# A change to a kernel

A Trainium2 kernel in Tile for eight cores. Each change is traced through the code before it is run; then its result is given, and at the end why.

## The inputs

From the reference program:

~~~python
kernel_name = 'mk_vit_tower_cls_d1_tok_img512_r4_51b2c3'
~~~

The reference program's inputs, by name, type and shape, before any split over the cores:

~~~text
x: bfloat16 [64, 3, 96, 96]
cls_tok: bfloat16 [1, 1, 128]
L0_tok_w: bfloat16 [128, 768]
L0_tok_b: bfloat16 [128]
L0_attn_Wq: bfloat16 [128, 128]
L0_attn_Wk: bfloat16 [128, 128]
L0_attn_Wv: bfloat16 [128, 128]
L0_attn_Wb: bfloat16 [8, 128]
L0_attn_mixing: bfloat16 [8, 128]
L0_attn_Wd: bfloat16 [128, 128]
L0_attn_bd: bfloat16 [128]
L0_ffn_g1: bfloat16 [128, 8]
L0_ffn_g2: bfloat16 [8, 128, 8]
L0_ffn_W1: bfloat16 [8, 8, 128, 256]
L0_ffn_b1: bfloat16 [8, 8, 256]
L0_ffn_W2: bfloat16 [8, 8, 256, 128]
L0_ffn_b2: bfloat16 [8, 8, 128]
~~~

## The kernel

This version passes the check below.

~~~python
import numpy as np
import concourse.bass as bass
import concourse.tile as tile
import ml_dtypes
from concourse import mybir
from concourse.dve_ops import TENSOR_MUL_SAT
from concourse.kernels.custom_comms.mesh import tile_mesh_allgather_device
BF = mybir.dt.bfloat16
F32 = mybir.dt.float32
F16 = mybir.dt.float16
I32 = mybir.dt.int32
ENG = mybir.EngineType
ALU = mybir.AluOpType
ACTF = mybir.ActivationFunctionType
X = mybir.AxisListType.X
L = 37
NB = 8
T = NB * L
TP = 100
NT = 3
NTOK = TP * NT
BIG = 3.0e38
LAG = 2
AHEAD = 3
SB = 16.0
def input_shard_spec():
    return {"x": (("core_a", "core_b", "hbm"), None, None, None)}
def kernel(tc: tile.TileContext, ins: dict, outs: list) -> None:
    nc = tc.nc
    out = outs[0]
    x = ins["x"]
    consts = np.zeros((128, 128), np.float32)
    consts[:, :128] = np.eye(128)
    ind = np.zeros((2, NTOK), np.float32)
    for t in range(T):
        ind[1 if t % L == 0 else 0, t] = 1.0
    consts_d = nc.inline_tensor(consts.astype(ml_dtypes.bfloat16), name="consts_tab")
    uc = np.ones((128, 3 * TP), np.float32)
    uc[:TP, :TP] = np.triu(np.ones((TP, TP)), 1) - 1000.0 * np.eye(TP)
    io = np.zeros((128, 304), np.float32)
    io[:, 0:300] = np.arange(300)[None, :] - 1000.0
    for t in range(NT):
        io[:, 300 + t] = np.arange(128) + 128 * t - 1000.0
    uc_d = nc.inline_tensor(uc.astype(ml_dtypes.bfloat16), name="uc_tab")
    io_d = nc.inline_tensor(io.astype(np.float16), name="io_tab")
    ind_d = nc.inline_tensor(ind.astype(ml_dtypes.bfloat16), name="ind_tab")
    from contextlib import ExitStack
    with ExitStack() as es:
        wp = es.enter_context(tc.sbuf_pool(name="wp", bufs=1))
        front = ExitStack()
        dp = es.enter_context(tc.tile_pool(name="dp", bufs=1, space=bass.MemoryType.DRAM))
        ph = es.enter_context(tc.psum_pool(name="ph", bufs=1))
        vp = es.enter_context(tc.sbuf_pool(name="vp", bufs=1))
        sp = front.enter_context(tc.sbuf_pool(name="sp", bufs=1))
        pp = es.enter_context(tc.psum_pool(name="pp", bufs=1))
        def bank(shape, dtype, name):
            return pp.tile(shape, dtype, name=name, tag="w", bufs=6)
        xs = sp.tile([96, 3, 768], BF, name="xs")
        xv = x.rearrange("b c (k r) w -> c b k (r w)", r=8)
        tokw = sp.tile([128, 768], BF, name="tokw")
        wqk = sp.tile([128, 2, 128], BF, name="wqk")
        wvd_in = sp.tile([128, 2, 128], BF, name="wvd_in")
        nc.scalar.dma_start(out=tokw[:], in_=ins["L0_tok_w"][:, :])
        for c in range(3):
            eng = (nc.sync, nc.scalar, nc.sync)[c]
            for b0 in range(0, 8, 8):
                eng.dma_start(out=xs[:, c, :], in_=xv[c])
        idb = wp.tile([128, 128], BF, name="idb")
        nc.gpsimd.dma_start(out=idb[:], in_=consts_d[:, :])
        bw = sp.tile([64, 2, 256], BF, name="bw")
        nc.gpsimd.dma_start(out=bw[:, 0, :], in_=ins["L0_ffn_b1"].rearrange("g e h -> (g e) h"))
        nc.gpsimd.dma_start(out=bw[:, 1, :], in_=ins["L0_ffn_W1"].rearrange("g e d h -> (g e) d h")[:, 127, :])
        mw = sp.tile([16, 128], BF, name="mw")
        nc.gpsimd.dma_start(out=mw[0:8], in_=ins["L0_attn_mixing"][:, :])
        nc.gpsimd.dma_start(out=mw[8:16], in_=ins["L0_attn_Wb"][:, :])
        indt = sp.tile([2, NTOK], BF, name="indt")
        nc.gpsimd.dma_start(out=indt[:], in_=ind_d[:, :])
        bc2 = sp.tile([2, 128], BF, name="bc2")
        nc.gpsimd.dma_start(out=bc2[0:1], in_=ins["L0_tok_b"][None, :])
        nc.gpsimd.dma_start(out=bc2[1:2], in_=ins["cls_tok"][0])
        nc.sync.dma_start(out=wqk[:, 0, :], in_=ins["L0_attn_Wq"][:, :])
        nc.sync.dma_start(out=wqk[:, 1, :], in_=ins["L0_attn_Wk"][:, :])
        nc.scalar.dma_start(out=wvd_in[:, 0, :], in_=ins["L0_attn_Wv"][:, :])
        nc.scalar.dma_start(out=wvd_in[:, 1, :], in_=ins["L0_attn_Wd"][:, :])
        bd = sp.tile([1, 128], BF, name="bd")
        nc.sync.dma_start(out=bd[:], in_=ins["L0_attn_bd"][None, :])
        gt = sp.tile([128, 72], F32, name="gt")
        gtb = sp.tile([128, 72], BF, name="gtb")
        nc.sync.dma_start(out=gtb[:, 0:8], in_=ins["L0_ffn_g1"][:, :])
        nc.sync.dma_start(out=gtb[:, 8:72].rearrange("d (g e) -> d g e", g=8), in_=ins["L0_ffn_g2"].rearrange("g d e -> d g e"))
        b2n = wp.tile([64, 128], BF, name="b2n")
        nc.sync.dma_start(out=b2n[:], in_=ins["L0_ffn_b2"].rearrange("g e h -> (g e) h"))
        uct = wp.tile([128, 3 * TP], BF, name="uct")
        nc.sync.dma_start(out=uct[:], in_=uc_d[:, :])
        iot = wp.tile([128, 304], F16, name="iot")
        nc.sync.dma_start(out=iot[:], in_=io_d[:, :])
        w1s, w2s = [], []
        for g in range(8):
            w1s.append(wp.tile([128, 8, 256], BF, name=f"w1_{g}"))
            w2s.append(wp.tile([128, 8, 2, 128], BF, name=f"w2_{g}"))
        nc.scalar.preload_act_table_set("natural_log_exp_and_others")
        ones = sp.tile([1, 128], BF, name="ones")
        nc.vector.memset(ones[:], 1.0)
        epst = sp.tile([128, 1], F32, name="epst")
        nc.vector.memset(epst[:], 1e-5)
        pT = sp.tile([128, 6, 3 * 128], BF, name="pT")
        nc.vector.memset(pT[:, :, 0:T].rearrange("p k (b l) -> p k b l", l=L)[:, :, :, 0], 0.0)
        nc.vector.memset(pT[:, :, T:], 0.0)
        onesE = sp.tile([128, 2, 2, 16], BF, name="onesE")
        nc.vector.memset(onesE[:], 0.0)
        nc.vector.memset(onesE[:, 0, 0, :], 1.0)
        nc.vector.memset(onesE[:, 1, 1, :], 1.0)
        xnT = sp.tile([128, 7 * L + 64 + 1], BF, name="xnT")
        nc.vector.memset(xnT[:, NTOK:], 0.0)
        AT = sp.tile([128, NB * 8 * L + 32], BF, name="AT")
        nc.vector.memset(AT[:, NB * 8 * L:], 0.0)
        ctxT = sp.tile([128, NTOK], BF, name="ctxT")
        nc.vector.memset(ctxT[:, T:], 0.0)
        vm = sp.tile([128, 2, 4, 4, 2, 16], BF, name="vm")
        nc.vector.memset(vm[:], 0.0)
        mine = wp.tile([128, NT, 128], BF, name="mine")
        every = wp.tile([128, 8, NT * 128], BF, name="every")
        nc.vector.memset(mine[:], 0.0)
        for g in range(2):
            nc.gpsimd.memset(w1s[g][:, 0, 0:1], 0.0)
        vrow = sp.tile([64, 256], BF, name="vrow")
        vra = sp.tile([64, 256], F32, name="vra")
        nc.gpsimd.tensor_scalar(vra[:], bw[:, 0, :], 1.0 / SB, None, op0=ALU.mult)
        nc.gpsimd.tensor_tensor(vrow[:], vra[:], bw[:, 1, :], op=ALU.subtract)
        vd = dp.tile([64, 256], BF, name="vd")
        nc.gpsimd.dma_start(out=vd[:], in_=vrow[:])
        for g in range(2, 8):
            nc.gpsimd.tensor_copy(w1s[g][0:64, 0, 0:1], vrow[:, 0:1])
        for g in range(8):
            nc.gpsimd.tensor_copy(w2s[g][0:64, 0, 0, 0:1], vrow[:, 0:1])
        def ztile(shape, dtype, name, val=0.0):
            t = wp.tile(shape, dtype, name=name)
            flat = t[:].rearrange("p " + " ".join("abc"[:len(shape) - 1]) + " -> p (" + " ".join("abc"[:len(shape) - 1]) + ")") if len(shape) > 2 else t[:]
            nc.gpsimd.memset(flat.bitcast(F32) if dtype == BF else flat, val)
            return t
        selg = ztile([128, NT, 8], BF, "selg")
        cg = ztile([128, NT, 192], BF, "cg")
        xb = ztile([128, NT, 128], BF, "xb")
        posP = ztile([128, NT, 8], F32, "posP", 5000.0)
        vbs = {}
        def load1(g):
            nc.sync.dma_start(out=w1s[g][:], in_=ins["L0_ffn_W1"][g].rearrange("e d h -> d e h"))
        def loadv(g):
            vbs[g] = vp.tile([128, 8, 256], BF, name="vb", tag="vb", bufs=3)
            nc.sync.dma_start(out=vbs[g][:], in_=vd[g * 8:(g + 1) * 8, :].partition_broadcast(128))
            nc.gpsimd.tensor_tensor(w1s[g][:], w1s[g][:], vbs[g][:], op=ALU.add)
        def load2(g):
            nc.sync.dma_start(out=w2s[g][:], in_=ins["L0_ffn_W2"][g].rearrange("e (p j) d -> p e j d", j=2))
        load1(0)
        load1(1)
        loadv(0)
        loadv(1)
        XgT = ztile([128, 8, NTOK], BF, "XgT")
        cTs = ztile([128, 8, NTOK], BF, "cTs")
        load1(2)
        load2(0)
        loadv(2)
        Ysb = ztile([128, 8, 384], BF, "Ysb")
        for g in range(3, 8):
            load1(g)
            loadv(g)
            load2(g - 2)
        load2(6)
        load2(7)
        DTb = ztile([128, 3, NT, 328], BF, "DTb")
        idf = sp.tile([128, 128], F32, name="idf")
        nid = sp.tile([100, 100], BF, name="nid")
        nc.vector.tensor_copy(idf[:], idb[:])
        nc.vector.tensor_scalar(nid[:], idb[0:100, 0:100], -1.0, None, op0=ALU.mult)
        pw = bank([128, 6, 128], BF, "pw")
        for k in range(6):
            nc.tensor.transpose(pw[:, k, :], tokw[:, k * 128:(k + 1) * 128], idb[:])
        wT = sp.tile([128, 6, 128], BF, name="wT")
        nc.scalar.copy(wT[:], pw[:])
        xr = sp.tile([96, 3, 6, 8, 16], BF, name="xr")
        for c in range(3):
            nc.vector.tensor_copy(xr[:, c], xs[:, c].rearrange("p (i w j) -> p w i j", i=8, w=6))
            pt = bank([128, 6, 96], BF, f"pt{c}")
            for w in range(6):
                nc.tensor.transpose(pt[:, w, :], xr[:, c, w].rearrange("p i j -> p (i j)"), idb[0:96, 0:96])
            ptv = pt.rearrange("p w (b k s) -> p s b k w", b=8, s=2)
            for s in range(2):
                for bh in range(2):
                    bs = slice(bh * 4, bh * 4 + 4)
                    dst = pT[:, c * 2 + s, bh * 4 * L:(bh * 4 + 4) * L].rearrange("p (b l) -> p b l", l=L)[:, :, 1:37].rearrange("p b (k w) -> p b k w", w=6)
                    if s == 0:
                        nc.vector.tensor_copy(dst, ptv[:, s, bs])
                    else:
                        nc.scalar.copy(dst, ptv[:, s, bs])
        h_ps = ph.tile([128, NT, 128], F32, name="h_ps", tag="h", bufs=1)
        first = True
        for k in range(6):
            for j in range(NT):
                nc.tensor.matmul(h_ps[:, j, :], lhsT=pT[:, k, j:384:NT], rhs=wT[:, k, :], start=first, stop=False, skip_group_check=True)
                first = False
        for j in range(NT):
            nc.tensor.matmul(h_ps[0:TP, j, :], lhsT=indt[:, j::NT], rhs=bc2[:], start=False, stop=True, skip_group_check=True)
        pm = bank([128, 16], BF, "pm")
        nc.tensor.transpose(pm[:], mw[:], idb[0:16, 0:16])
        mwT = sp.tile([128, 16], F32, name="mwT")
        nc.vector.tensor_scalar(mwT[:], pm[:], 0.25, None, op0=ALU.mult)
        wkm = sp.tile([128, 8, 128], BF, name="wkm")
        for h in range(8):
            nc.vector.tensor_scalar(wkm[:, h, :], wqk[:, 1, :], mwT[:, h:h + 1], None, op0=ALU.mult)
        M = sp.tile([128, 8, 128], BF, name="M")
        pMs = []
        for i in range(2):
            pM = bank([128, 4, 128], F32, f"pM{i}")
            nc.tensor.matmul(pM[:], lhsT=wqk[:, 0, :], rhs=wkm[:, i * 4:(i + 1) * 4, :], start=True, stop=True)
            pMs.append(pM)
        wvd = sp.tile([128, 2, 128], BF, name="wvd")
        pv = bank([128, 2, 128], BF, "pv")
        nc.tensor.transpose(pv[:, 0, :], wvd_in[:, 0, :], idb[:])
        nc.tensor.transpose(pv[:, 1, :], wvd_in[:, 1, :], idb[:])
        po = tc.keep_in_program_order
        def norm_stats(src, name, pin):
            st = wp.tile([TP, NT, 6], F32, name=name + "st")
            mv = wp.tile([TP, NT, 2], F32, name=name + "mv")
            lv = wp.tile([TP, NT], F32, name=name + "lv")
            rs = wp.tile([TP, NT], F32, name=name + "rs")
            for j in range(NT):
                pin(nc.vector.bn_stats(st[:, j, :], src[0:TP, j, :]))
                pin(nc.vector.bn_aggr(mv[:, j, :], st[:, j, :]))
            pin(nc.scalar.activation(lv[:], mv[:, :, 1], ACTF.Ln, bias=epst[0:TP, :]))
            pin(nc.scalar.activation(rs[:], lv[:], ACTF.Exp, scale=-0.5))
            return mv, rs
        xn = sp.tile([TP, NT, 128], BF, name="xn")
        mv1, rs1 = norm_stats(h_ps, "l1", lambda i: i)
        for i in range(2):
            tc.keep_in_program_order(nc.scalar.copy(M[:, i * 4:(i + 1) * 4, :], pMs[i][:]))
        tc.keep_in_program_order(nc.scalar.copy(wvd[:], pv[:]))
        for j in range(NT):
            nc.vector.tensor_scalar(xn[:, j, :], h_ps[0:TP, j, :], mv1[:, j, 0:1], rs1[:, j:j + 1], op0=ALU.subtract, op1=ALU.mult)
        pxt = bank([128, NT, TP], BF, "pxt")
        for j in range(NT):
            nc.tensor.transpose(pxt[:, j, :], xn[:, j, :], idb[0:TP, 0:TP])
        nc.vector.tensor_copy(xnT[:, 0:NTOK].rearrange("p (t j) -> p j t", j=NT), pxt[:])
        ATv = AT[:, 0:NB * 8 * L].rearrange("p (b h l) -> p b h l", b=NB, h=8)
        for h in range(8):
            pA = bank([128, T], F32, f"pA{h}")
            nc.tensor.matmul(pA[:], lhsT=M[:, h, :], rhs=xnT[:, 0:T], start=True, stop=True)
            pAv = pA.rearrange("p (b l) -> p b l", b=NB)
            if h % 2 == 0:
                nc.vector.tensor_scalar(ATv[:, :, h, :], pAv, mwT[:, 8 + h:9 + h], None, op0=ALU.add)
            else:
                nc.scalar.activation(ATv[:, :, h, :], pAv, ACTF.Identity, bias=mwT[:, 8 + h:9 + h])
        for j in range(NT):
            nc.tensor.matmul(h_ps[0:TP, j, :], lhsT=ones[:, 0:TP], rhs=bd[:], start=False, stop=False, skip_group_check=True)
        cen = sp.tile([128, 128], F32, name="cen")
        nc.vector.tensor_scalar(cen[:], idf[:], -1.0 / 128, None, op0=ALU.add)
        nc.vector.tensor_copy(gt[:], gtb[:])
        pgc = bank([128, 72], F32, "pgc")
        nc.tensor.matmul(pgc[:], lhsT=cen[:], rhs=gt[:], start=True, stop=True)
        gc = sp.tile([128, 72], F32, name="gc")
        nc.scalar.copy(gc[:], pgc[:])
        pvv = bank([128, 4, 128], F32, "pvv")
        for b in range(8):
            o = 64 * (b % 2)
            nc.tensor.matmul(pvv[o:o + 64, b // 2, :], lhsT=xnT[:, b * L:b * L + 64], rhs=wvd[:, 0, :], start=True, stop=True, tile_position=(0, o))
        mxs, PTs = [], []
        pSs, pSTs = [], []
        for i in range(4):
            pS = bank([128, 6, L], F32, f"pS{i}")
            for q in range(6):
                b, ch = 2 * i + q // 3, q % 3
                o = b * 8 * L + ch * 100
                nc.tensor.matmul(pS[:, q, :], lhsT=AT[:, o:o + 128], rhs=xnT[:, b * L:(b + 1) * L], start=True, stop=True)
            mx = sp.tile([100, 6], BF, name=f"mx{i}")
            nc.vector.tensor_reduce(mx[:], pS[0:100], axis=X, op=ALU.max)
            mxs.append(mx)
        pvw = pvv.rearrange("p i (h two c) -> p i h two c", two=2, c=16)
        nc.scalar.copy(vm[:, 0, :, :, 0, :], pvw[:, :, :, 0, :])
        nc.scalar.copy(vm[:, 1, :, :, 1, :], pvw[:, :, :, 1, :])
        pCD = [pp.tile([128, 2, 4, L], F32, name="pCD0", tag="y", bufs=1), bank([128, 2, 4, L], F32, "pCD1")]
        for i in range(4):
            pST = bank([128, 8 * L], F32, f"pST{i}")
            for u in range(2):
                b, o = 2 * i + u, 64 * u
                nc.tensor.matmul(pST[o:o + 64, :], lhsT=xnT[:, b * L:b * L + 64], rhs=AT[:, b * 8 * L:(b + 1) * 8 * L], start=True, stop=False, tile_position=(0, o), skip_group_check=True)
            for u in range(2):
                o = 64 * u
                for ch in range(3):
                    n = 100 if ch < 2 else 96
                    nc.tensor.matmul(pST[o:o + 64, ch * 100:ch * 100 + n], lhsT=mxs[i][:, u * 3 + ch:u * 3 + ch + 1].to_broadcast([100, 64]), rhs=nid[:, 0:n], start=False, stop=ch == 2, tile_position=(0, o), skip_group_check=True)
            if i % 2 == 0:
                PTs.append(sp.tile([128, 2, 8, L], BF, name=f"PT{i}"))
            nc.scalar.activation(PTs[i // 2][:, i % 2], pST.rearrange("p (h l) -> p h l", h=8), ACTF.Exp)
        def head_sums(which, i, n):
            for hq in range(4):
                for par in range(2):
                    for u in range(2):
                        o = 64 * u
                        lt = (vm[o:o + L, par, i, hq] if which == 0 else onesE[o:o + L, par]).rearrange("p a c -> p (a c)")
                        nc.tensor.matmul(pCD[u][32 * hq:32 * hq + 32, which, i:i + n, :], lhsT=lt, rhs=PTs[i // 2][o:o + L, i % 2:i % 2 + n, 2 * hq + par, :],
                                         start=par == 0, stop=par == 1, tile_position=(o, 32 * hq), skip_group_check=True)
        for i in range(0, 4, 2):
            head_sums(0, i, 1)
            head_sums(1, i, 2)
            head_sums(0, i + 1, 1)
        ctv = ctxT[:, 0:T].rearrange("p (i u l) -> p u i l", u=2, l=L)
        for u in range(2):
            rD = sp.tile([128, 4, L], F32, name=f"rD{u}")
            lD = sp.tile([128, 4, L], F32, name=f"lD{u}")
            nc.scalar.activation(lD[:], pCD[u][:, 1], ACTF.Ln)
            nc.scalar.activation(rD[:], lD[:], ACTF.Exp, scale=-1.0)
            nc.vector.tensor_tensor(ctv[:, u], pCD[u][:, 0], rD[:], op=ALU.mult)
        for j in range(NT):
            nc.tensor.matmul(h_ps[0:TP, j, :], lhsT=ctxT[:, j:NTOK:NT], rhs=wvd[:, 1, :], start=False, stop=True, skip_group_check=True)
        hS = [wp.tile([TP, 128], F32, name=f"hS{j}") for j in range(NT)]
        xfT = [wp.tile([128, TP], F32, name=f"xfT{j}") for j in range(NT)]
        pxf = [bank([128, TP], F32, f"pxf{j}") for j in range(NT)]
        for j in range(NT):
            po(nc.scalar.copy(hS[j][:], h_ps[0:TP, j, :]))
        for j in range(NT):
            po(nc.tensor.transpose(pxf[j][:], hS[j][:], idf[0:TP, 0:TP]))
        pl = bank([TP, NT, 72], F32, "pl")
        for j in range(NT):
            po((nc.scalar.copy if j == 1 else nc.vector.tensor_copy)(xfT[j][:], pxf[j][:]))
            po(nc.tensor.matmul(pl[:, j, :], lhsT=xfT[j][:], rhs=gc[:], start=True, stop=True))
        st2, mv2 = wp.tile([TP, NT, 6], F32, name="st2"), wp.tile([TP, NT, 2], F32, name="mv2")
        lv2, rs2 = wp.tile([TP, NT], F32, name="lv2"), wp.tile([TP, NT], F32, name="rs2")
        mx8 = wp.tile([TP, NT, 8], F32, name="mx8")
        def stats(j):
            po(nc.vector.bn_stats(st2[:, j, :], hS[j][:]))
            po(nc.vector.bn_aggr(mv2[:, j, :], st2[:, j, :]))
        stats(0)
        stats(1)
        for j in range(NT):
            po(nc.vector.max(mx8[:, j, :], pl[:, j, 0:8]))
        po(nc.vector.tensor_tensor(selg[0:TP], pl[:, :, 0:8], mx8[:, :, 1:2].to_broadcast([TP, NT, 8]), op=ALU.is_ge))
        stats(2)
        po(nc.scalar.activation(lv2[:], mv2[:, :, 1], ACTF.Ln, bias=epst[0:TP, :]))
        po(nc.scalar.activation(rs2[:], lv2[:], ACTF.Exp, scale=-0.5))
        plv = pl.rearrange("p j (r e) -> p j r e", e=8)
        def rt(name, R, last=8):
            return wp.tile([TP, NT, R, last] if last else [TP, NT, R], F32, name=name)
        cntI = wp.tile([1, 4, 8], I32, name="cntI")
        cntF = wp.tile([1, 3, 8], F32, name="cntF")
        ppos = bank([TP, 4, 8], F32, "ppos")
        def slots():
            po(nc.tensor.matmul(ppos[:, 0:3, :], lhsT=uct[0:TP, 0:TP], rhs=selg[0:TP], start=True, stop=False, skip_group_check=True))
            for i in range(NT):
                po(nc.tensor.matmul(ppos[:, i + 1:4, :], lhsT=uct[0:TP, TP:2 * TP], rhs=selg[0:TP, i:i + 1, :].to_broadcast([TP, 3 - i, 8]), start=False, stop=i == 2, skip_group_check=True))
        def slots_out():
            po(nc.vector.tensor_copy(posP[0:TP], ppos[:, 0:3, :]))
            po(nc.vector.tensor_scalar(cntI[:, 1], ppos[0:1, 3, :], 48.0, None, op0=ALU.max))
        slots2 = [lambda t=t: po(nc.vector.tensor_scalar(cntF[:, t], cntI[:, 1], 128.0 * (t + 1), None, op0=ALU.is_gt)) for t in range(2)] + [
            lambda: po(nc.vector.tensor_scalar(cntI[:, 2:4], cntF[:, 0:2], 124.0, 4.0, op0=ALU.mult, op1=ALU.add)),
            lambda: po(nc.vector.tensor_tensor(cntF[:, 2], cntF[:, 0], cntF[:, 1], op=ALU.add)),
            lambda: po(nc.vector.tensor_scalar(cntI[:, 0], cntF[:, 2], 128.0, 128.0, op0=ALU.mult, op1=ALU.add))]
        why = "computed as max(count, 48) with a count of at most 300, as 4 or 128, or as 128, 256 or 384"
        regs = {}
        used = {}
        def pin_new(start):
            ins = nc.cur_bb.bb.instructions
            new = [i for i in ins[start:]]
            last = {}
            for i in ins[:start]:
                last[i.engine] = i
            for i in new:
                p = last.get(i.engine)
                if p is not None:
                    tc.add_manual_dep(i, p.name, mybir.DependencyInfo(mybir.DependencyClass.NoSync, mybir.DependencyReason.DATA), reason="program order")
                last[i.engine] = i
        def load_regs(engs, row, keys, lo, hi, why):
            n = len(keys)
            start = len(nc.cur_bb.bb.instructions)
            for eng, e in engs:
                _, vals = nc.values_load_multi_w_load_instructions(cntI[0:1, row:row + n, :].rearrange("p r g -> p (r g)"), engines=[eng], min_val=lo, max_val=hi, skip_runtime_bounds_check_because=why)
                base = used.get(eng, 0)
                used[eng] = base + 8 * n
                for q in range(2 * n):
                    rs = [e.shape_register(base + q * 4 + i) for i in range(4)]
                    e.move_shape(rs, [[(1, vals[q * 4 + i])] for i in range(4)])
                    for i in range(4):
                        regs[eng, keys[q // 2], (q % 2) * 4 + i] = rs[i]
            pin_new(start)
        def rP(ap, g):
            return ap.shape_from_register(regs[ENG.PE, "n", g])
        def rA(ap, g, key="n"):
            return ap.shape_from_register(regs[ENG.Activation, key, g])
        def rV(ap, g, key="n"):
            return ap.shape_from_register(regs[ENG.DVE, key, g])
        pb = wp.tile([128, 8, NTOK], F16, name="pb")
        D = wp.tile([128, 8, NT, NTOK], BF, name="D")
        def onehot(g):
            for j in range(NT):
                po(nc.vector.tensor_scalar(rV(D[:, g, j, :], g), rV(iot[:, 0:NTOK], g), posP[:, j, g:g + 1], None, op0=ALU.is_equal))
        def dispatch(g, alloc):
            px = alloc([128, NTOK], F32, "px")
            for j in range(NT):
                po(nc.tensor.matmul(rP(px[:], g), lhsT=xb[:, j, :], rhs=rP(D[:, g, j, :], g), start=j == 0, stop=j == NT - 1))
            po(nc.scalar.activation(rA(XgT[:, g, :], g), rA(px[:], g), ACTF.Copy))
        def slot_gates(g, alloc):
            pg = alloc([128, NTOK], F32, "pg")
            for j in range(NT):
                po(nc.tensor.matmul(rP(pg[:], g), lhsT=cg[:, j, 8 * g:8 * g + 128], rhs=rP(D[:, g, j, :], g), start=j == 0, stop=j == NT - 1))
            po(nc.scalar.activation(rA(cTs[0:8, g, :], g), rA(pg[0:8, :], g), ACTF.Copy))
        def posbc_mm(g, alloc):
            pq = alloc([128, NTOK], F32, "pq")
            for j in range(NT):
                po(nc.tensor.matmul(pq[:, j * TP:NTOK], lhsT=selg[:, j, g:g + 1].to_broadcast([128, 128]), rhs=uct[:, 0:NTOK - j * TP], start=j == 0, stop=j == NT - 1, skip_group_check=True))
            return lambda: po(nc.scalar.copy(pb[:, g, :], pq[:]))
        def posbc(g, alloc):
            posbc_mm(g, alloc)()
        tt, V, A = nc.vector.tensor_tensor, nc.vector, nc.scalar
        def bc8(ap, R):
            return ap.unsqueeze(3).to_broadcast([TP, NT, R, 8])
        class Level2:
            def __init__(self, r0, r1, nm):
                self.r0, self.R = r0, r1 - r0
                R = self.R
                self.lg = plv[:, :, r0:r1, :]
                self.m1, self.m2, self.den, self.rden, self.c1 = (rt(q + nm, R, 0) for q in ("m1", "m2", "den", "rden", "c1"))
                self.lz, self.ez, self.t2, self.sel, self.cu = (rt(q + nm, R) for q in ("lz", "ez", "t2", "sel", "cu"))
            def peak(self):
                po(V.tensor_reduce(self.m1[:], self.lg, axis=X, op=ALU.max))
            def diff(self):
                po(tt(self.lz[:], self.lg, bc8(self.m1[:], self.R), op=ALU.subtract))
            def exps(self):
                for j in range(NT):
                    po(A.activation(self.ez[:, j], self.lz[:, j], ACTF.Exp, scale=rs2[:, j:j + 1]))
            def tail(self):
                R, r = self.R, self.r0 - 1
                return [
                    lambda: po(V.scalar_tensor_tensor(self.t2[:], self.lz[:], 0.0, self.ez[:], op0=ALU.is_lt, op1=ALU.mult)),
                    lambda: po(V.tensor_reduce(self.m2[:], self.t2[:], axis=X, op=ALU.max)),
                    lambda: po(tt(self.sel[:], self.ez[:], bc8(self.m2[:], R), op=ALU.is_ge)),
                    lambda: po(V.tensor_scalar(self.den[:], self.m2[:], 1.0, None, op0=ALU.add)),
                    lambda: po(tt(self.cu[:], self.sel[:], self.ez[:], op=ALU.mult)),
                    lambda: po(V.reciprocal(self.rden[:], self.den[:])),
                    lambda: po(tt(self.c1[:], w1g[:, :, r:r + R], self.rden[:], op=ALU.mult)),
                    lambda: po(tt(cg[0:TP, :, 8 * r:8 * (r + R)].rearrange("p j (g e) -> p j g e", e=8), self.cu[:], bc8(self.c1[:], R), op=ALU.mult)),
                ]
        w1g = wp.tile([TP, NT, 8], F32, name="w1g")
        lza, ezA, cuA = (wp.tile([TP, NT, 8], F32, name=q) for q in ("lza", "ezA", "cuA"))
        denA, rdenA, nmr = (wp.tile([TP, NT], F32, name=q) for q in ("denA", "rdenA", "nmr"))
        g3 = [TP, NT, 8]
        slots()
        B0, B1, B2 = Level2(1, 3, "b"), Level2(3, 5, "c"), Level2(5, 9, "d")
        B0.peak()
        po(tt(lza[:], pl[:, :, 0:8], mx8[:, :, 0:1].to_broadcast(g3), op=ALU.subtract))
        B0.diff()
        B0.exps()
        slots_out()
        po(tt(lza[:], lza[:], rs2.unsqueeze(2).to_broadcast(g3), op=ALU.mult))
        po(V.scalar_tensor_tensor(nmr[:], mv2[:, :, 0], -1.0, rs2[:], op0=ALU.mult, op1=ALU.mult))
        po(A.activation(ezA[:], lza[:], ACTF.Exp))
        plS = rt("plS", 6)
        po(A.copy(plS[:], plv[:, :, 3:9, :]))
        B1.lg, B2.lg = plS[:, :, 0:2], plS[:, :, 2:6]
        load_regs(((ENG.Activation, nc.scalar),), 1, ["n"], 4, 384, why)
        for j in range(NT):
            po(A.activation(xb[0:TP, j, :], h_ps[0:TP, j, :], ACTF.Identity, scale=rs2[:, j:j + 1], bias=nmr[:, j:j + 1]))
        for j in range(NT):
            po(V.tensor_scalar(D[:, 0, j, :], iot[:, 0:NTOK], posP[:, j, 0:1], None, op0=ALU.is_equal))
        cps = [posbc_mm(0, lambda sh, dt, nm: pp.tile(sh, dt, name=nm, tag="y", bufs=1))] + [posbc_mm(i, bank) for i in range(1, 5)]
        tA = [
            lambda: po(tt(cuA[:], selg[0:TP], ezA[:], op=ALU.mult)),
            lambda: po(V.tensor_reduce(denA[:], cuA[:], axis=X, op=ALU.add)),
            lambda: po(V.reciprocal(rdenA[:], denA[:])),
            lambda: po(tt(w1g[:], cuA[:], rdenA.unsqueeze(2).to_broadcast(g3), op=ALU.mult)),
        ]
        tB = B0.tail()
        def fix():
            po(V.tensor_scalar(xb[0:TP, :, 127], xb[0:TP, :, 127], SB, None, op0=ALU.add))
        for f in (slots2[0], tA[0], tB[0], slots2[1], tA[1], tB[1], tA[2], slots2[2], tB[2], tA[3], tB[3], slots2[3], tB[4], fix, tB[5], slots2[4], tB[6], tB[7]):
            f()
        load_regs(((ENG.PE, nc.tensor),), 1, ["n"], 4, 384, why)
        cps[0]()
        dispatch(0, bank)
        cps[1]()
        load_regs(((ENG.DVE, nc.vector),), 0, ["y", "n"], 4, 384, why)
        slot_gates(0, bank)
        load_regs(((ENG.PE, nc.tensor),), 2, ["t1", "t2"], 4, 384, why)
        onehot(1)
        onehot(2)
        cps[2]()
        dispatch(1, bank)
        slot_gates(1, bank)
        for c in cps[3:]:
            c()
        front.close()
        hp = es.enter_context(tc.sbuf_pool(name="hp", bufs=1))
        misc = side = bank
        iof = wp.tile([128, NT], F32, name="iof")
        nc.vector.tensor_copy(iof[:], iot[:, 300:303])
        Xes, hs, ys, DTs = {}, {}, {}, {}
        Yts = [wp.tile([128, NT, 128], BF, name=f"Yt{i}") for i in range(2)]
        for t in Yts:
            nc.gpsimd.memset(t.rearrange("p t d -> p (t d)").bitcast(F32), 0.0)
        def gate(k):
            g, e = k // 8, k % 8
            if e == 0:
                Xes[g] = hp.tile([128, 8, NTOK], BF, name="Xe", tag="Xe", bufs=2)
            pc = misc([128, NTOK], F32, "pc")
            po(nc.tensor.matmul(rP(pc[:], g), lhsT=idb[:, e:e + 1].to_broadcast([128, 128]), rhs=rP(cTs[:, g, :], g), start=True, stop=True))
            po(nc.vector.custom_op(TENSOR_MUL_SAT, out=rV(Xes[g][:, e, :], g), in0=rV(pc[:], g), in1=rV(XgT[:, g, :], g), s0=BIG, s1=-BIG))
        def layer1(k):
            g, e = k // 8, k % 8
            w1v = w1s[g].rearrange("d e (p j) -> d e j p", j=2)
            h = hs[k] = hp.tile([128, 2, NTOK], BF, name="h", tag="h", bufs=5)
            for j in range(2):
                z = misc([128, NTOK], F32, "z")
                po(nc.tensor.matmul(rP(z[:], g), lhsT=w1v[:, e, j, :], rhs=rP(Xes[g][:, e, :], g), start=True, stop=True))
                po(nc.scalar.activation(rA(h[:, j, :], g), rA(z[:], g), ACTF.Relu))
        def layer2(k):
            g, e = k // 8, k % 8
            if e == 0:
                ys[g] = pp.tile([128, NTOK], F32, name="yg", tag="y", bufs=1)
            h = hs.pop(k)
            for j in range(2):
                po(nc.tensor.matmul(rP(ys[g][:], g), lhsT=w2s[g][:, e, j, :], rhs=rP(h[:, j, 0:NTOK], g), start=e == 0 and j == 0, stop=e == 7 and j == 1, skip_group_check=True))
            if e == 7:
                po(nc.scalar.activation(rA(Ysb[:, g, 0:NTOK], g), rA(ys[g][:], g), ACTF.Copy))
        def onehot_t(g):
            DT = DTs[g] = DTb[:, g % 3]
            for t in range(NT):
                po(nc.vector.tensor_scalar(DT[:, t, 0:NTOK], pb[:, g, :], iof[:, t:t + 1], None, op0=ALU.is_equal))
        def flip(g):
            pY = side([128, NT, 128], BF, "pY")
            for t in range(NT):
                po(nc.tensor.transpose(pY[:, t, :], Ysb[:, g, t * 128:(t + 1) * 128], idb[:]))
            po(nc.vector.tensor_copy(rV(Yts[g % 2].rearrange("p t d -> p (t d)"), g, "y"), rV(pY.rearrange("p t d -> p (t d)"), g, "y")))
        def combine(g):
            for t in range(NT):
                for j in range(NT):
                    lhsT = DTs[g][:, t, j * TP:j * TP + 128]
                    o, r = h_ps[:, j, :], Yts[g % 2][:, t, :]
                    if t > 0:
                        rg = regs[ENG.PE, f"t{t}", g]
                        o, r = o.shape_from_register(rg), r.shape_from_register(rg)
                    po(nc.tensor.matmul(o, lhsT=lhsT, rhs=r, start=False, stop=True, skip_group_check=True))
        def bias2():
            pcT = side([64, NT, TP], BF, "pcT")
            for j in range(NT):
                po(nc.tensor.transpose(pcT[:, j, :], cg[0:TP, j, 0:64], idb[0:TP, 0:TP]))
            cT = hp.tile([64, NT, TP], BF, name="cT")
            po(nc.vector.tensor_copy(cT[:], pcT[:]))
            return cT
        def bias2b(cT):
            for j in range(NT):
                po(nc.tensor.matmul(h_ps[0:TP, j, :], lhsT=cT[:, j, :], rhs=b2n[:], start=False, stop=True, skip_group_check=True))
        cTb = {}
        def b2a():
            cTb[0] = bias2()
        sides = {}
        def at(k, f, *args):
            sides.setdefault(k, []).append(lambda: f(*args))
        at(0, B1.peak)
        at(0, B1.diff)
        at(0, B1.exps)
        for i, f in enumerate(B1.tail()):
            at(1 + i // 2, f)
        at(2, dispatch, 2, side)
        at(5, slot_gates, 2, side)
        at(6, onehot, 3)
        at(7, B2.peak)
        at(8, B2.diff)
        at(8, B2.exps)
        for i, f in enumerate(B2.tail()):
            at(10 + i // 2, f)
        at(17, b2a)
        at(19, lambda: bias2b(cTb[0]))
        for g in range(1, 6):
            at(8 * g + 2, dispatch, g + 2, side)
            at(8 * g + 4, slot_gates, g + 2, side)
        for g in range(4, 8):
            at(8 * (g - 3) + 5, onehot, g)
        for g, k in ((5, 4), (6, 20), (7, 22)):
            at(k, posbc, g, side)
        for k in range(AHEAD):
            gate(k)
        for k in range(64 + LAG + 8):
            g, e = k // 8, k % 8
            if k + AHEAD < 64:
                gate(k + AHEAD)
            if k < 64:
                layer1(k)
            for f in sides.get(k, ()):
                f()
            if e == 1 and 0 < g <= 8:
                onehot_t(g - 1)
            if e == LAG + 1 and 0 < g <= 8:
                flip(g - 1)
            if e == LAG + 3 and 0 < g <= 8:
                combine(g - 1)
            if LAG <= k < 64 + LAG:
                layer2(k - LAG)
        nc.vector.tensor_copy(mine[0:TP], h_ps[0:TP])
        tile_mesh_allgather_device(tc, every[:], mine.rearrange("p j d -> p (j d)"), "R p f -> S p R f", replica_groups=[list(range(8))])
        ov = out.rearrange("(r b) l d -> r (b l) d", r=8)
        n = T // NT
        nc.sync.dma_start(out=ov[:, 0:n * NT, :].rearrange("r (p j) d -> p r (j d)", j=NT), in_=every[0:n])
        nc.scalar.dma_start(out=ov[:, n * NT:T, :].rearrange("r (p j) d -> p r (j d)", p=1), in_=every[n:n + 1, :, 0:(T - n * NT) * 128])
~~~

## The check

Each version is built for the chip and then run in the instruction-level simulator with its race detector on. The run must end, and the outputs must be finite and agree with the reference within bounds. A version can fail by a data race, a semaphore race, a deadlock, NaN or inf, wrong values, a read of memory that it has not written, or a refusal by the build. The simulator fills memory that was never written with NaN and refuses most reads of bytes that still belong to an earlier tile. Tile gives a tile its slot at its first write; tiles of one tag take their slots in the order in which the code first writes them, while other ready work may be reordered; a deadlock over slots is found when the kernel is built. The race detector takes semaphore waits and drains, with what follows from them, as order. Queue order serves between TensorE's matmuls and transposes, except in the row-tile case below; on another engine it does not order a compute instruction's write after an earlier compute instruction's read, whatever the distance. It also counts as data races, when nothing orders them, two engines on one PSUM bank and 32-partition quadrant, reads included; two matmuls from different row tiles of one tiling mode into one bank and quadrant; and two Pool instructions in which different Q7 cores both read or both write the same 16 partitions, the cores being counted from each operand's start partition. A wait on an engine's compute instruction covers its earlier compute instructions. Most reads of SBUF or PSUM bytes last written under another tensor's name are refused, padding included.

## Change 1, to the kernel above

~~~diff
--- before.py
+++ after.py
@@ -155,19 +155,22 @@
         load1(1)
         loadv(0)
         loadv(1)
+        Df = ztile([128, 8, NT * NTOK + 84], BF, "D")
+        D = Df[:, :, 0:NT * NTOK].rearrange("p g (j n) -> p g j n", j=NT)
         XgT = ztile([128, 8, NTOK], BF, "XgT")
         cTs = ztile([128, 8, NTOK], BF, "cTs")
         load1(2)
         load2(0)
         loadv(2)
         Ysb = ztile([128, 8, 384], BF, "Ysb")
+        Yts = ztile([128, 8, 384], BF, "Yts").rearrange("p g (t d) -> p g t d", t=NT)
         for g in range(3, 8):
             load1(g)
             loadv(g)
             load2(g - 2)
         load2(6)
         load2(7)
-        DTb = ztile([128, 3, NT, 328], BF, "DTb")
+        DTb = ztile([128, 2, NT * NTOK + 32], BF, "DTb")
         idf = sp.tile([128, 128], F32, name="idf")
         nid = sp.tile([100, 100], BF, name="nid")
         nc.vector.tensor_copy(idf[:], idb[:])
@@ -339,7 +342,7 @@
         plv = pl.rearrange("p j (r e) -> p j r e", e=8)
         def rt(name, R, last=8):
             return wp.tile([TP, NT, R, last] if last else [TP, NT, R], F32, name=name)
-        cntI = wp.tile([1, 4, 8], I32, name="cntI")
+        cntI = wp.tile([1, 5, 8], I32, name="cntI")
         cntF = wp.tile([1, 3, 8], F32, name="cntF")
         ppos = bank([TP, 4, 8], F32, "ppos")
         def slots():
@@ -348,12 +351,13 @@
                 po(nc.tensor.matmul(ppos[:, i + 1:4, :], lhsT=uct[0:TP, TP:2 * TP], rhs=selg[0:TP, i:i + 1, :].to_broadcast([TP, 3 - i, 8]), start=False, stop=i == 2, skip_group_check=True))
         def slots_out():
             po(nc.vector.tensor_copy(posP[0:TP], ppos[:, 0:3, :]))
-            po(nc.vector.tensor_scalar(cntI[:, 1], ppos[0:1, 3, :], 48.0, None, op0=ALU.max))
-        slots2 = [lambda t=t: po(nc.vector.tensor_scalar(cntF[:, t], cntI[:, 1], 128.0 * (t + 1), None, op0=ALU.is_gt)) for t in range(2)] + [
-            lambda: po(nc.vector.tensor_scalar(cntI[:, 2:4], cntF[:, 0:2], 124.0, 4.0, op0=ALU.mult, op1=ALU.add)),
+            po(nc.vector.tensor_scalar(cntI[:, 2], ppos[0:1, 3, :], 48.0, None, op0=ALU.max))
+        slots2 = [lambda t=t: po(nc.vector.tensor_scalar(cntF[:, t], cntI[:, 2], 128.0 * (t + 1), None, op0=ALU.is_gt)) for t in range(2)] + [
+            lambda: po(nc.vector.tensor_scalar(cntI[:, 3:5], cntF[:, 0:2], 124.0, 4.0, op0=ALU.mult, op1=ALU.add)),
             lambda: po(nc.vector.tensor_tensor(cntF[:, 2], cntF[:, 0], cntF[:, 1], op=ALU.add)),
-            lambda: po(nc.vector.tensor_scalar(cntI[:, 0], cntF[:, 2], 128.0, 128.0, op0=ALU.mult, op1=ALU.add))]
-        why = "computed as max(count, 48) with a count of at most 300, as 4 or 128, or as 128, 256 or 384"
+            lambda: po(nc.vector.tensor_scalar(cntI[:, 1], cntF[:, 2], 128.0, 128.0, op0=ALU.mult, op1=ALU.add)),
+            lambda: po(nc.vector.tensor_scalar(cntI[:, 0], cntF[:, 2], 1.0 * NTOK, 1.0 * NTOK, op0=ALU.mult, op1=ALU.add))]
+        why = "computed as max(count, 48) with a count of at most 300, as 4 or 128, as 128, 256 or 384, or as 300, 600 or 900"
         regs = {}
         used = {}
         def pin_new(start):
@@ -386,8 +390,6 @@
             return ap.shape_from_register(regs[ENG.Activation, key, g])
         def rV(ap, g, key="n"):
             return ap.shape_from_register(regs[ENG.DVE, key, g])
-        pb = wp.tile([128, 8, NTOK], F16, name="pb")
-        D = wp.tile([128, 8, NT, NTOK], BF, name="D")
         def onehot(g):
             for j in range(NT):
                 po(nc.vector.tensor_scalar(rV(D[:, g, j, :], g), rV(iot[:, 0:NTOK], g), posP[:, j, g:g + 1], None, op0=ALU.is_equal))
@@ -401,13 +403,6 @@
             for j in range(NT):
                 po(nc.tensor.matmul(rP(pg[:], g), lhsT=cg[:, j, 8 * g:8 * g + 128], rhs=rP(D[:, g, j, :], g), start=j == 0, stop=j == NT - 1))
             po(nc.scalar.activation(rA(cTs[0:8, g, :], g), rA(pg[0:8, :], g), ACTF.Copy))
-        def posbc_mm(g, alloc):
-            pq = alloc([128, NTOK], F32, "pq")
-            for j in range(NT):
-                po(nc.tensor.matmul(pq[:, j * TP:NTOK], lhsT=selg[:, j, g:g + 1].to_broadcast([128, 128]), rhs=uct[:, 0:NTOK - j * TP], start=j == 0, stop=j == NT - 1, skip_group_check=True))
-            return lambda: po(nc.scalar.copy(pb[:, g, :], pq[:]))
-        def posbc(g, alloc):
-            posbc_mm(g, alloc)()
         tt, V, A = nc.vector.tensor_tensor, nc.vector, nc.scalar
         def bc8(ap, R):
             return ap.unsqueeze(3).to_broadcast([TP, NT, R, 8])
@@ -454,12 +449,11 @@
         plS = rt("plS", 6)
         po(A.copy(plS[:], plv[:, :, 3:9, :]))
         B1.lg, B2.lg = plS[:, :, 0:2], plS[:, :, 2:6]
-        load_regs(((ENG.Activation, nc.scalar),), 1, ["n"], 4, 384, why)
+        load_regs(((ENG.Activation, nc.scalar),), 2, ["n"], 4, 900, why)
         for j in range(NT):
             po(A.activation(xb[0:TP, j, :], h_ps[0:TP, j, :], ACTF.Identity, scale=rs2[:, j:j + 1], bias=nmr[:, j:j + 1]))
         for j in range(NT):
             po(V.tensor_scalar(D[:, 0, j, :], iot[:, 0:NTOK], posP[:, j, 0:1], None, op0=ALU.is_equal))
-        cps = [posbc_mm(0, lambda sh, dt, nm: pp.tile(sh, dt, name=nm, tag="y", bufs=1))] + [posbc_mm(i, bank) for i in range(1, 5)]
         tA = [
             lambda: po(tt(cuA[:], selg[0:TP], ezA[:], op=ALU.mult)),
             lambda: po(V.tensor_reduce(denA[:], cuA[:], axis=X, op=ALU.add)),
@@ -469,31 +463,21 @@
         tB = B0.tail()
         def fix():
             po(V.tensor_scalar(xb[0:TP, :, 127], xb[0:TP, :, 127], SB, None, op0=ALU.add))
-        for f in (slots2[0], tA[0], tB[0], slots2[1], tA[1], tB[1], tA[2], slots2[2], tB[2], tA[3], tB[3], slots2[3], tB[4], fix, tB[5], slots2[4], tB[6], tB[7]):
+        for f in (slots2[0], tA[0], tB[0], slots2[1], tA[1], tB[1], tA[2], slots2[2], tB[2], tA[3], tB[3], slots2[3], tB[4], fix, tB[5], slots2[4], tB[6], slots2[5], tB[7]):
             f()
-        load_regs(((ENG.PE, nc.tensor),), 1, ["n"], 4, 384, why)
-        cps[0]()
+        load_regs(((ENG.PE, nc.tensor),), 2, ["n"], 4, 900, why)
         dispatch(0, bank)
-        cps[1]()
-        load_regs(((ENG.DVE, nc.vector),), 0, ["y", "n"], 4, 384, why)
+        load_regs(((ENG.DVE, nc.vector),), 0, ["d", "y", "n"], 4, 900, why)
         slot_gates(0, bank)
-        load_regs(((ENG.PE, nc.tensor),), 2, ["t1", "t2"], 4, 384, why)
+        load_regs(((ENG.PE, nc.tensor),), 3, ["t1", "t2"], 4, 900, why)
         onehot(1)
         onehot(2)
-        cps[2]()
         dispatch(1, bank)
         slot_gates(1, bank)
-        for c in cps[3:]:
-            c()
         front.close()
         hp = es.enter_context(tc.sbuf_pool(name="hp", bufs=1))
         misc = side = bank
-        iof = wp.tile([128, NT], F32, name="iof")
-        nc.vector.tensor_copy(iof[:], iot[:, 300:303])
         Xes, hs, ys, DTs = {}, {}, {}, {}
-        Yts = [wp.tile([128, NT, 128], BF, name=f"Yt{i}") for i in range(2)]
-        for t in Yts:
-            nc.gpsimd.memset(t.rearrange("p t d -> p (t d)").bitcast(F32), 0.0)
         def gate(k):
             g, e = k // 8, k % 8
             if e == 0:
@@ -519,19 +503,21 @@
             if e == 7:
                 po(nc.scalar.activation(rA(Ysb[:, g, 0:NTOK], g), rA(ys[g][:], g), ACTF.Copy))
         def onehot_t(g):
-            DT = DTs[g] = DTb[:, g % 3]
+            pD = side([128, NT * NTOK], BF, "pD")
             for t in range(NT):
-                po(nc.vector.tensor_scalar(DT[:, t, 0:NTOK], pb[:, g, :], iof[:, t:t + 1], None, op0=ALU.is_equal))
+                for j in range(NT):
+                    po(nc.tensor.transpose(pD[:, t * NTOK + j * TP:t * NTOK + (j + 1) * TP], Df[0:TP, g, j * NTOK + t * 128:j * NTOK + t * 128 + 128], idb[0:TP, 0:TP]))
+            po(nc.vector.tensor_copy(rV(DTb[:, g % 2, 0:NT * NTOK], g, "d"), rV(pD[:], g, "d")))
         def flip(g):
             pY = side([128, NT, 128], BF, "pY")
             for t in range(NT):
                 po(nc.tensor.transpose(pY[:, t, :], Ysb[:, g, t * 128:(t + 1) * 128], idb[:]))
-            po(nc.vector.tensor_copy(rV(Yts[g % 2].rearrange("p t d -> p (t d)"), g, "y"), rV(pY.rearrange("p t d -> p (t d)"), g, "y")))
+            po(nc.vector.tensor_copy(rV(Yts[:, g].rearrange("p t d -> p (t d)"), g, "y"), rV(pY.rearrange("p t d -> p (t d)"), g, "y")))
         def combine(g):
             for t in range(NT):
                 for j in range(NT):
-                    lhsT = DTs[g][:, t, j * TP:j * TP + 128]
-                    o, r = h_ps[:, j, :], Yts[g % 2][:, t, :]
+                    lhsT = DTb[:, g % 2, t * NTOK + j * TP:t * NTOK + j * TP + 128]
+                    o, r = h_ps[:, j, :], Yts[:, g, t, :]
                     if t > 0:
                         rg = regs[ENG.PE, f"t{t}", g]
                         o, r = o.shape_from_register(rg), r.shape_from_register(rg)
@@ -572,8 +558,6 @@
             at(8 * g + 4, slot_gates, g + 2, side)
         for g in range(4, 8):
             at(8 * (g - 3) + 5, onehot, g)
-        for g, k in ((5, 4), (6, 20), (7, 22)):
-            at(k, posbc, g, side)
         for k in range(AHEAD):
             gate(k)
         for k in range(64 + LAG + 8):
~~~

### Trace

1. Hunks, in order.
- Zero tiles: `Df` [128, 8, 984] BF16 with a view `D`; `Yts` [128, 8, 384] replaces two `Yt{i}` tiles; `DTb` becomes [128, 2, 932].
- `cntI` gains a row: 0 "d", 1 "y", 2 "n", 3 "t1", 4 "t2". `slots2` gains a sixth function. `why` changes.
- The old `pb` and `D` tiles go, and `posbc_mm`/`posbc` go.
- `load_regs` calls get new rows, and `hi` becomes 900. The `cps` calls go.
- `iof` and the late memsets of `Yts` go.
- `onehot_t` now transposes `Df` on TensorE into a tag "w" bank, `pD`, and copies it under register "d".
- `flip` and `combine` index the new `Yts` and `DTb`. Three `posbc` side calls go.

2. SBUF. `Df` takes 15744 bytes per partition against 14400. `DTb` takes 3728 against 5904. `Yts` takes 6144 against 1536. `pb` gave back 4800. The net is 1344 - 2176 + 4608 - 4800 = -1024 bytes, with `iof` also gone and `cntI` up 32. The space does not grow.

3. Zero fill. `ztile` flattens and bitcasts to F32: 8*984 = 7872 and 2*932 = 1864 elements, both even. `Df[:, :, 0:NT * NTOK]` keeps 900 of 984 columns and splits them into (3, 300), a legal view of the one tile. Columns 900..983 stay zero under the name of `Df`. `D` exists before `onehot` and `dispatch` are called.

4. Is the Pool memset of `Df` ordered before VectorE's one-hots? Both touch the same tile, so Tile sees a write after a write and adds the wait. Pool's memset follows `loadv(1)`, which needs only sync-queue DMAs and `vd`; nothing there waits on a one-hot. No cycle arises.

5. Count rows. `slots_out` writes row 2 with max(count, 48). The next functions make cntF 0 and 1, rows 3:5 (4 or 128), cntF 2, row 1 (128, 256, 384) and row 0 (300, 600, 900). `slots2[5]` runs before `tB[7]`, ahead of the VectorE load. That load starts at row 0 with ["d", "y", "n"]; ScalarE and TensorE take "n" at row 2; TensorE takes "t1", "t2" at row 3. Every key meets its row.

6. Registers. VectorE now takes 24 shape registers, indices 0..23. TensorE already takes 8 + 16 = 24 in the unchanged scheme. One load now yields 24 values where the largest was 16; whether a scalar register limit lies between is not shown. The `hi` of 900 also covers "n" on 300-column operands. The earlier 384 already exceeded 300 (and 128 for "t1"), so the bound was not matched against the operand's extent there. The real "n" stays at most 300.

7. Is `pD` legal? 900 BF16 elements are 1800 bytes, inside one 2048-byte bank. Each transpose takes `Df[0:100, g, ...128 columns]` with a 100x100 identity and yields [128, 100] BF16. The starts are multiples of 100 elements, hence of 200 bytes, with an even length of 100. The Trainium skill's PSUM page says a 2-byte transpose writes aligned pairs, each element at its own address when runs start on 4 bytes and have even length; that holds. It also clears the bank's bits and overwrites, which is harmless because nothing accumulates in `pD`.

8. Edges of the transposes. t=0, j=0 reads columns 0..127. t=1, j=1 reads 428..555. t=2, j=2 reads 600+256 = 856..983, exactly the end of `Df`. t=2, j=0 reads 256..383, of which 300..383 belong to j=1's slots 0..83. So rows 44..127 of the t=2 block carry wrong one-hots. Do they reach the result? Their partner is `Yts[44:128, g, 2, :]`, made from `Ysb[:, g, 300:384]`. `Ysb` is zeroed over 384 columns and `layer2` writes only 0:NTOK, so that partner is zero, or never copied and zero from `ztile`. The product is zero.

9. Columns of `D` past "n" are not written by `onehot`; they hold the memset's zero, which the transposes read legally. For g=0 all 300 columns are written. Unselected tokens and rows 100..127 (posP 5000) match nothing.

10. Partial copies. With count 100, d = 300 and y = 128, so only block t=0 of `DTb` is refreshed. Blocks 1 and 2 hold zeros on first use, or group g-2's one-hots later. `combine` still runs t=1 and t=2 with four columns. Does stale data add something? `Yts[:, g, 1]` and `Yts[:, g, 2]` are now private to g and still zero, so the stale finite weights add zero. With count 200, d = 600 and y = 256; block 2 alone is stale and meets zeros. With count 296 everything is fresh. Sharing `Yts` over groups would have broken this; the eight slots close it.

11. `combine` weights: `t * NTOK + j * TP + 128` at most 600+200+128 = 928, below 932. Columns 900..931 are zeroed. The extra 28 columns land on `h_ps` partitions 100..127, finite, and `mine[0:TP]` never reads them. For t=0, j=0, output row i takes D's token i of block j, sum over slots: the wanted inverse of dispatch. The one-hot values are exact in BF16.

12. Schedule. `onehot_t(g)` runs at k = 8g+9. `onehot(3)` is at k=6, `onehot(4)` at 13, `onehot(7)` at 37, all well before their transposes. Group 2's first copy into slot 0 comes at k=25; `combine(0)`, the last reader, was at k=13. Group 7's comes at k=65 and `combine(5)` was at 53. Tile adds a wait for that read in any case. `flip(g)` follows `layer2(8g+7)` at k = 8g+9.

13. Bank slots. Tag "w" has six, plus "y" and "h": eight banks. A `pD` is written by nine pinned transposes and freed by one pinned VectorE copy, which waits only on them and on older readers of `DTb`. Could the pinned queues cross? TensorE and VectorE both see `gate`, sides, `pD`, `flip` in written order, so each release stands before anything that needs it. The removed "y" use, `cps[0]`, leaves `pCD0` followed by `yg`; no released tile was needed as a gate.

14. Races. VectorE reads `pD` after the transposes by Tile's wait, and other engines have different banks. The transposes start at partition 0 with 100 contraction rows, so no small row tiles meet in one bank. Removing `pb` removes its sole readers too, and no remaining line names `pb`, `iof` or `posbc`.

15. Weighing. The riskiest accesses are the stale `DTb` blocks and the overrunning t=2 transposes; the zeros of the per-group `Yts` and of `Ysb` past 300 cancel both. The remaining doubt is the builder's treatment of 24 values in one VectorE load and the 900 bound. The forecast is that the version passes.

Verdict before the run: it passes the check (chance of passing: 80 in 100).

### Result

The version passed the check.

## Why change 1 passed

A near version read memory that it had not written, or went out of bounds:

~~~text
concourse.bass_interp.WorkerFailure: Worker process crashed during simulation: 1 (exit code 1), 2 (exit code 1), 3 (exit code 1), 4 (exit code 1), 5 (exit code 1), 6 (exit code 1), 7 (exit code 1), 8 (exit code 1)
Worker 1 raised RuntimeError: Attempt to read data for psum tensor pD_1378 (id: 135) accessed memory that's potentially conflicting with
- pM1_357 (line 57, id: 8)
(The other workers' errors are in this exception's `raised`, and on stderr.)
~~~

From that version to this one:

~~~diff
--- before.py
+++ after.py
@@ -156,5 +156,6 @@
         loadv(0)
         loadv(1)
-        D = ztile([128, 8, NT * NTOK], BF, "D").rearrange("p g (j n) -> p g j n", j=NT)
+        Df = ztile([128, 8, NT * NTOK + 84], BF, "D")
+        D = Df[:, :, 0:NT * NTOK].rearrange("p g (j n) -> p g j n", j=NT)
         XgT = ztile([128, 8, NTOK], BF, "XgT")
         cTs = ztile([128, 8, NTOK], BF, "cTs")
@@ -505,7 +506,6 @@
             pD = side([128, NT * NTOK], BF, "pD")
             for t in range(NT):
-                m = min(128, NTOK - t * 128)
                 for j in range(NT):
-                    po(nc.tensor.transpose(pD[0:m, t * NTOK + j * TP:t * NTOK + (j + 1) * TP], D[0:TP, g, j, t * 128:t * 128 + m], idb[0:TP, 0:TP]))
+                    po(nc.tensor.transpose(pD[:, t * NTOK + j * TP:t * NTOK + (j + 1) * TP], Df[0:TP, g, j * NTOK + t * 128:j * NTOK + t * 128 + 128], idb[0:TP, 0:TP]))
             po(nc.vector.tensor_copy(rV(DTb[:, g % 2, 0:NT * NTOK], g, "d"), rV(pD[:], g, "d")))
         def flip(g):
~~~

The easiest place to break was the VectorE copy in `onehot_t`, which reads `rV(pD[:], g, "d")`: all 128 partitions, and all 900 columns when the register holds 900. `pD` is a fresh tile in a reused "w" bank, so every byte read must first be written under that name.

Here each transpose takes 128 columns, `Df[0:TP, g, j * NTOK + t * 128:j * NTOK + t * 128 + 128]`, so each [128, 100] block is written on all 128 partitions. The 84 padding columns make this legal at the end: t=2, j=2 reads 856..983 of 984.

The near version used `m = min(128, NTOK - t * 128)`, which is 44 for t=2, and wrote `pD[0:m, ...]`. Columns 600..899 on partitions 44..127 stayed unwritten under `pD`. Its run was refused on a read of `pD_1378` that may overlap `pM1_357`, an earlier tile of the same tag. The copy is the only reader of `pD`, so it is the refused read; it reaches those columns only for a group whose "d" is 900. The rule is the checker's, borne out by the message: most reads of bytes last written under another tensor's name are refused, a VectorE copy's among them.

The full-height transposes put the next token block's one-hots (for j=2, the padding zeros) into rows 44..127 of block 2. They add zero, because `Ysb` and the per-group `Yts` are zero there.

On a chip. No chip run of this version is shown, and a pass in the simulator leaves that open.

The trace in hindsight. The forecast was right. Steps 7 and 8 carry it: each transpose yields [128, 100], and the last read ends at column 983 of `Df`. The trace never joined that shape to the copy's full-height read of `pD[:]`, so the hazard of the near version was closed only by implication. Steps 8 and 10 do close the values.

Step 13 is false in "which waits only on them and on older readers of `DTb`": the copies for groups 0 and 1, the first into each slot, also follow the Pool memset that `ztile` makes of `DTb`. No cycle comes of it, since that memset depends on no `pD`. Step 10 is too narrow in "or group g-2's one-hots later": where group g-2's own copy was partial, the block still holds an older group's one-hots or the memset's zeros, which are finite too and meet the same zeros.

The result settles the doubt of step 6: one VectorE load of 24 values and the bound 900 were accepted.

To carry over. When blocks of different height are transposed into one reused PSUM tile and evacuated by a single full-height copy, check that every partition and column of the copy was written under that tile's name, the short last block above all. Then check that padding values admitted there meet zeros.
